# A change to a kernel

A Trainium2 kernel in Tile for eight cores. Each change is traced through the code before it is run; then its result is given, and at the end why.

## The inputs

From the reference program:

~~~python
kernel_name = 'mk_cond_seq_d2_seqx_r2_52c14e'
~~~

The reference program's inputs, by name, type and shape, before any split over the cores:

~~~text
x: bfloat16 [8, 512, 512]
cond_1024: bfloat16 [8, 512]
L0_cond_g1: bfloat16 [512]
L0_cond_w_ada1: bfloat16 [1024, 512]
L0_cond_b_ada1: bfloat16 [1024]
L0_cond_w_qkv: bfloat16 [1536, 512]
L0_cond_b_qkv: bfloat16 [1536]
L0_cond_w_proj: bfloat16 [512, 512]
L0_cond_b_proj: bfloat16 [512]
L0_cond_g2: bfloat16 [512]
L0_cond_w_ada2: bfloat16 [1024, 512]
L0_cond_b_ada2: bfloat16 [1024]
L0_cond_w_fc1: bfloat16 [2048, 512]
L0_cond_b_fc1: bfloat16 [2048]
L0_cond_w_fc2: bfloat16 [512, 2048]
L0_cond_b_fc2: bfloat16 [512]
L1_cond_norm1_w: bfloat16 [512]
L1_cond_film1_w: bfloat16 [512, 1024]
L1_cond_film1_b: bfloat16 [1024]
L1_cond_q_w: bfloat16 [512, 512]
L1_cond_q_b: bfloat16 [512]
L1_cond_k_w: bfloat16 [512, 512]
L1_cond_k_b: bfloat16 [512]
L1_cond_v_w: bfloat16 [512, 512]
L1_cond_v_b: bfloat16 [512]
L1_cond_proj_w: bfloat16 [512, 512]
L1_cond_proj_b: bfloat16 [512]
L1_cond_norm2_w: bfloat16 [512]
L1_cond_film2_w: bfloat16 [512, 1024]
L1_cond_film2_b: bfloat16 [1024]
L1_cond_mlp_w1: bfloat16 [512, 2048]
L1_cond_mlp_b1: bfloat16 [2048]
L1_cond_mlp_w2: bfloat16 [2048, 512]
L1_cond_mlp_b2: bfloat16 [512]
~~~

## The kernel

This version passes the check below. Parts that the changes do not touch are left out, as marked.

~~~python
from contextlib import ExitStack
from concourse import mybir
import concourse.bass as bass
AF = mybir.ActivationFunctionType
ALU = mybir.AluOpType
AX = mybir.AxisListType
BF = mybir.dt.bfloat16
F16 = mybir.dt.float16
F32 = mybir.dt.float32
I16 = mybir.dt.int16
ALL8 = ("core_a", "core_b", "hbm")
AB = ("core_a", "core_b")
GROUPS = [list(range(8))]
# ... lines 14 to 34 left out
def kernel(tc, ins, outs):
    nc = tc.nc
    out = outs[0]
    V, S, G, T = nc.vector, nc.scalar, nc.gpsimd, nc.tensor
    ET = mybir.EngineType
    L0 = lambda n: ins["L0_cond_" + n]
    L1 = lambda n: ins["L1_cond_" + n]
    with ExitStack() as es:
        es.enter_context(tc.manual_schedule())
        cp = es.enter_context(tc.sbuf_pool(name="cp", bufs=1))
        wp = es.enter_context(tc.sbuf_pool(name="wp", bufs=1))
        rp = es.enter_context(tc.sbuf_pool(name="rp", bufs=1))
# ... lines 47 to 52 stand in the diff
            return gp.tile([128, n], dt, name="g", tag="g")
        def load(eng, pool, shape, nm, ap):
            t = pool.tile(shape, BF, name=nm)
            eng.dma_start(out=t[:], in_=ap)
            return t
        wa1 = load(nc.sync, st, [128, 512], "wa1", L0("w_ada1")[:, :])
        cc_ = load(nc.scalar, cp, [8, 512], "cond", ins["cond_1024"][:, :])
        wqkv = load(nc.sync, st, [128, 768], "wqkv", L0("w_qkv")[:, :].rearrange("(p j) i -> p (j i)", j=6))
        ba1 = load(nc.scalar, cp, [8, 128], "ba1", L0("b_ada1")[:].partition_broadcast(8))
# ... lines 62 to 68 stand in the diff
            tc.add_manual_dep(dma.ins, inst.ins.name,
                              mybir.DependencyInfo(mybir.DependencyClass.Sync, mybir.DependencyReason.DATA),
                              reason="keep bulk loads behind a small exchange")
        idb = cp.tile([128, 128], BF, name="idb")
        idf = cp.tile([128, 128], F32, name="idf")
        idh = cp.tile([128, 128], F16, name="idh")
        onf = cp.tile([128, 128], F32, name="onf")
        onb = cp.tile([1, 128], BF, name="onb")
        G.memset(idf[:], 0.0)
        G.affine_select(out=idf[:], in_=idf[:], pattern=[[-1, 128]], compare_op=ALU.not_equal, fill=1.0, base=0,
# ... lines 79 to 82 left out
        V.tensor_copy(idh[:], idf[:])
        cnt = cp.tile([1, 6], F32, name="cnt")
        for i, n in enumerate((1024 * 512, 1536 * 512, 1024 * 512, 512 * 512, 2048 * 512, 2048 * 512)):
# ... lines 86 to 90 left out
        p1536 = cp.tile([128, 1], F32, name="p1536")
        V.memset(p1536[:], 1536.0)
# ... lines 93 to 101 left out
        def rstd_of(ss, n):
            ms = sp.tile([128, 4], F32, name="ms", tag="ms")
            G.tensor_scalar(out=ms[:, :n], in0=ss, scalar1=1e-6, scalar2=None, op0=ALU.add)
            rs = sp.tile([128, 4], F32, name="rstd", tag="rstd")
            G.tensor_tensor(out=rs[:, :n], in0=ms[:, :n], in1=mhalf[:, :n], op=ALU.pow)
            return rs
        def quant(xm, dst):
            m = sp.tile([128, 4], F32, name="qm", tag="qm")
            V.tensor_reduce(out=m[:, 0:1], in_=xm, axis=AX.X, op=ALU.max, apply_absolute_value=True)
            V.tensor_scalar(out=m[:, 1:2], in0=m[:, 0:1], scalar1=1e-5, scalar2=1.0 / 127, op0=ALU.max, op1=ALU.mult)
            V.reciprocal(m[:, 2:3], m[:, 1:2])
            y = wk_.tile([128, 512], F16, name="qy", tag="qy", bufs=3)
            V.tensor_scalar(out=y[:], in0=xm, scalar1=m[:, 2:3], scalar2=1536.0, op0=ALU.mult, op1=ALU.add)
            V.tensor_scalar(out=dst, in0=y[:], scalar1=1536.0, scalar2=m[:, 1:2], op0=ALU.subtract, op1=ALU.mult)
        def transpose4(src, dst, eng, pool=None):
            ps = (pool or gps)(BF)
            for k in range(4):
                T.transpose(ps[:, 128 * k:128 * k + 128], src[:, 128 * k:128 * k + 128], idb[:])
            v = ps[:].rearrange("p (k c) -> p k c", c=128)
            if eng is S:
                S.activation(dst, v, AF.Copy)
            else:
                V.tensor_copy(dst, v)
        def modq_a(xnt, A, B, E=V):
            xm = wk_.tile([128, 512], BF, name="xm", tag="xm", bufs=4)
# ... lines 127 to 144 stand in the diff
            V.tensor_tensor(out=xm[:], in0=xm[:], in1=B[:], op=ALU.add)
            xq = wk_.tile([128, 512], BF, name="xq", tag="xq", bufs=3)
            quant(xm[:], xq[:])
            transpose4(xq[:], dst, eng, pool)
        x1a = cp.tile([1, 8, 2], F32, name="x1a")
        x1b = cp.tile([1, 8, 4], F32, name="x1b")
        e1r = st.tile([1, 8, 128], BF, name="e1r")
        e2r = cp.tile([1, 8, 640], BF, name="e2r")
        w1_ = wp.tile([128, 8192], BF, name="w1", tag="w1")
        qkvT = w1_[:, 0:6144].rearrange("p (r f) -> p r f", r=8)
        projT = w1_[:, 6144:8192].rearrange("p (r f) -> p r f", r=8)
        fc1T = wp.tile([128, 8, 1024], BF, name="fc1T", tag="w2")
# ... lines 157 to 169 stand in the diff
                cc.wait_inc(cc.sems[i], inc, acquire=[acq])
            junk = st.tile([128, 1024], BF, name="junk")
            acc = st.tile([128, 2], F32, name="acc")
            accb = st.tile([128, 4], F32, name="accb")
            def sums(a, c0, n, dst, i):
                ps = sps()
                T.matmul(ps[0:1, 0:n], onf[:, 0:1], a[:, 0:n], start=True, stop=True)
                x = st.tile([1, 4], F32, name="x1s%d" % i)
                r = V.tensor_tensor(out=x[:, 0:n], in0=ps[0:1, 0:n], in1=cnt[:, c0:c0 + n], op=ALU.mult)
                share(dst[:], x[:, 0:n], i, dst[:])
                return r
            V.tensor_reduce(out=acc[:, 0:1], in_=wa1[:], axis=AX.X, op=ALU.add, apply_absolute_value=True)
            S.activation(junk[:, 0:768], wqkv[:], AF.Abs, accum_out=acc[:, 1:2])
            cm = st.tile([8, 4], F32, name="cm")
            V.tensor_reduce(out=cm[:, 0:1], in_=cc_[:], axis=AX.X, op=ALU.max, apply_absolute_value=True)
            V.tensor_scalar(out=cm[:, 1:2], in0=cm[:, 0:1], scalar1=1e-5, scalar2=1.0 / 127, op0=ALU.max, op1=ALU.mult)
            V.reciprocal(cm[:, 2:3], cm[:, 1:2])
            sent_a = sums(acc, 0, 2, x1a, 0)
            xt = rp.tile([128, 4, 512], BF, name="xt")
            for t in range(0, 4, 2):
                d = nc.sync.dma_start(out=xt[:, t:t + 2],
                                      in_=ins["x"][0].rearrange("(p t) f -> p t f", t=4)[:, t:t + 2])
                if t == 0:
                    after(d, sent_a)
            wq = load(nc.sync, st, [128, 512], "wq", L1("q_w")[:, :])
# ... lines 195 to 208 stand in the diff
                T.transpose(ps[:, 32 + 8 * k:40 + 8 * k], cc_[:, 128 * k:128 * k + 128], idb[0:8, 0:8])
            S.activation(junk[:], wf1[:], AF.Abs, accum_out=accb[:, 2:3])
            V.tensor_reduce(out=accb[:, 0:1], in_=wa2[:], axis=AX.X, op=ALU.add, apply_absolute_value=True)
            V.tensor_copy(cT[:].rearrange("p a k b -> p (a k b)"), ps[:, 0:64])
            V.tensor_reduce(out=accb[:, 1:2], in_=wpr[:], axis=AX.X, op=ALU.add, apply_absolute_value=True)
            V.tensor_reduce(out=accb[:, 3:4], in_=wf2[:], axis=AX.X, op=ALU.add, apply_absolute_value=True)
            sums(accb, 2, 4, x1b, 1)
            def scales(xr, n, nm):
                ps = sps()
                T.matmul(ps[:, 0:8 * n], onf[0:1, :], xr[:].rearrange("p r f -> p (r f)"), start=True, stop=True)
                isw = cp.tile([128, n], F32, name="isw" + nm)
                sw = cp.tile([128, n], F32, name="sw" + nm)
                V.tensor_reduce(out=isw[:], in_=ps[:, 0:8 * n].rearrange("p (r f) -> p f r", r=8), axis=AX.X,
                                op=ALU.add)
# ... lines 223 to 235 stand in the diff
            def tpevac(ps, nb, dst, eng):
                v = ps[:, 0:128 * nb].rearrange("p (j c) -> p j c", c=128)
                if eng is V:
                    V.tensor_scalar(out=dst, in0=v, scalar1=1536.0, scalar2=None, op0=ALU.subtract)
                else:
                    S.activation(dst, v, AF.Identity, bias=m1536[:, 0:1])
            ssx = st.tile([128, 4], F32, name="ssx")
            for t in range(4):
                S.activation(junk[:, 0:512], xt[:, t], AF.Square, scale=512 ** -0.5, accum_out=ssx[:, t:t + 1])
            iswa, swa = scales(x1a, 2, "a")
            a1T = st.tile([128, 4, 128], BF, name="a1T")
            pa = tpost(tern(wa1, swa[:, 0:1], 512, "a1"), 4)
            yq = tern(wqkv, swa[:, 1:2], 768, "qkv")
            tpevac(pa, 4, a1T[:], V)
            ps = sps()
            for k in range(4):
                T.matmul(ps[0:8, 0:128], cT[:, 0, k], a1T[:, k], start=(k == 0), stop=(k == 3))
            e1 = st.tile([8, 128], BF, name="e1")
            sent_e1 = V.scalar_tensor_tensor(out=e1[:], in0=ps[0:8, 0:128], scalar=iswa[0:8, 0:1], in1=ba1[:],
                                             op0=ALU.mult, op1=ALU.add)
            share(e1r[:], e1[:], 2, e1r[:], rearrange="R (S p) f -> S p R f")
            qkvS = st.tile([128, 768], BF, name="qkvS")
            tpevac(tpost(yq, 6), 6, qkvS[:].rearrange("p (c j) -> p j c", j=6), V)
            rx = rstd_of(ssx[:], 4)
            share(qkvT, qkvS[:], 3, w1_[:, 0:6144])
# ... lines 261 to 263 left out
            for nm, src, n in (
                ("bqk", L0("b_qkv")[0:1024], 8), ("bf1", L0("b_fc1")[:], 16), ("mb1", L1("mlp_b1")[:], 16),
                ("n1", L1("norm1_w")[:], 4), ("n2", L1("norm2_w")[:], 4), ("qb", L1("q_b")[:], 4),
                ("vb", L1("v_b")[:], 4),
            ):
                d = nc.sync.dma_start(out=stg[r0:r0 + n, :], in_=src.rearrange("(r c) -> r c", c=128))
                if r0 == 0:
                    after(d, sent_e1)
                rows[nm] = r0
# ... lines 273 to 306 stand in the diff
                a = cp.tile([128, 512], BF, name="modA" + nm)
                V.scalar_tensor_tensor(out=a[:], in0=ps[:], scalar=1.0, in1=gb[:], op0=ALU.add, op1=ALU.mult)
                ps = pool()
                T.matmul(ps[:], onb[0:1, :], er[:, 4:8, 0:128], start=True, stop=True)
                b = cp.tile([128, 512], BF, name="modB" + nm)
                if eng is S:
                    S.activation(b[:], ps[:], AF.Copy)
# ... lines 314 to 338 stand in the diff
            kT = rp.tile([128, 4, 512], BF, name="kT", tag="d")
            vv = rp.tile([128, 4, 512], BF, name="vv", tag="e")
            isa = lambda i: iswa[:, i:i + 1]
            isb = lambda i: iswb[:, i:i + 1]
            def proj_q(g, hf):
                tk = slice(256 * hf, 256 * hf + 256)
                ps = gps(n=256)
                for k in range(4):
                    T.matmul(ps[:], WQ[:, k, 128 * g:128 * g + 128], xdT[:, k, tk], start=(k == 0), stop=(k == 3))
                V.tensor_scalar(out=qT[:, g, tk], in0=ps[:], scalar1=isa(1), scalar2=col("bqk", g), op0=ALU.mult,
                                op1=ALU.add)
            def proj_k(g):
                ps = gps()
                for k in range(4):
                    T.matmul(ps[:], WQ[:, k, 512 + 128 * g:640 + 128 * g], xdT[:, k], start=(k == 0), stop=(k == 3))
                    if k == 1:
# ... lines 355 to 417 stand in the diff
            yield
            fcol = []
            for i, nm in ((0, "n1"), (1, "n2")):
                ps = gps()
                for r in range(8):
                    T.matmul(ps[:, r:r + 1], e2r[:, r, 128 + 128 * i:256 + 128 * i], onb[0:1, 0:1], start=True,
                             stop=True)
                f = cp.tile([128, 8], F32, name="fcol%d" % i)
                V.scalar_tensor_tensor(out=f[:, 0:4], in0=ps[:, 0:4], scalar=1.0, in1=vec[:, rows[nm]:rows[nm] + 4],
                                       op0=ALU.add, op1=ALU.mult)
                V.tensor_copy(f[:, 4:8], ps[:, 4:8])
                fcol.append(f)
                yield
            ps = gps()
            T.matmul(ps[:], onb[0:1, :], e2r[:, 0:2, 384:640], start=True, stop=True)
            bvp = cp.tile([128, 512], BF, name="bvp")
            V.tensor_copy(bvp[:], ps[:])
            ucol = cp.tile([128, 4], F32, name="ucol")
            V.tensor_copy(ucol[:].rearrange("p (h t) -> p h t", h=2), aw[:, 0:2, 256:258])
            late.update(A2=A2, B2=B2, fcol=fcol, bvp=bvp, ucol=ucol)
        late = {}
        res = es.enter_context(tc.sbuf_pool(name="res", bufs=10, reuse_waits="tile"))
        oT = [rp.tile([128, 4, 256], BF, name="oT%d" % i, tag="f%d" % i) for i in range(2)]
        zs = [cp.tile([128, 256], BF, name="zs%d" % i) for i in range(2)]
        odT = rp.tile([128, 4, 512], BF, name="odT", tag="a")
        x1, x2, x3 = [None] * 4, [None] * 4, [None] * 4
        xdT2 = rp.tile([128, 4, 512], BF, name="xdT2", tag="b")
        SC0 = 32 ** -0.5
        def sumsq(x):
            j = wk_.tile([128, 512], BF, name="sqj", tag="qj")
            ss = sp.tile([128, 1], F32, name="ss", tag="ss")
            S.activation(j[:], x[:], AF.Square, scale=512 ** -0.5, accum_out=ss[:])
            return rstd_of(ss[:], 1)
        def attn_out(t, pool):
            hf, tk = t // 2, slice(128 * (t % 2), 128 * (t % 2) + 128)
            pz = pool(BF)
            T.transpose(pz[:, 0:128], zs[hf][:, tk], idb[:])
# ... lines 455 to 458 left out
            G.tensor_tensor(out=xb[:], in0=xt[:, t], in1=bpb[:], op=ALU.add)
            rz = sp.tile([128, 4, 4], F32, name="rz", tag="rz")
            zv = pz[:, 0:128].rearrange("p (h r) -> p r h", h=4)
            V.reciprocal(rz[:, :, 0:2], zv[:, 0:4, 2:4])
            V.reciprocal(rz[:, :, 2:4], zv[:, 0:4, 0:2])
            ot = wk_.tile([128, 512], BF, name="ot", tag="ot")
            V.tensor_tensor(out=ot[:].rearrange("p (a d) -> p a d", d=32), in0=ps[:].rearrange("p (a d) -> p a d", d=32),
                            in1=rz[:].rearrange("p g h -> p (g h)").unsqueeze(2).to_broadcast([128, 16, 32]),
                            op=ALU.mult)
            V.tensor_tensor(out=ot[:], in0=ot[:], in1=bvb[:], op=ALU.add)
            oq = wk_.tile([128, 512], BF, name="oq", tag="oq")
            quant(ot[:], oq[:])
            yield
            transpose4(oq[:], odT[:, :, 128 * t:128 * t + 128], V, pool)
            yield
# ... lines 474 to 477 left out
            V.scalar_tensor_tensor(out=x1[t][:], in0=ps[:], scalar=isb(1), in1=xb[:], op0=ALU.mult, op1=ALU.add)
            yield
            rs = sumsq(x1[t])
            yield
            xn1 = wk_.tile([128, 512], BF, name="xn1", tag="xn1")
            V.tensor_scalar(out=xn1[:], in0=x1[t][:], scalar1=rs[:, 0:1], scalar2=None, op0=ALU.mult)
            G.tensor_tensor(out=x1[t][:], in0=x1[t][:], in1=bf2b[:], op=ALU.add)
            xm = modq_a(xn1[:], late["A2"], late["B2"])
            xq = wk_.tile([128, 512], BF, name="xq", tag="xq", bufs=3)
# ... lines 487 to 495 stand in the diff
        P = {}
        def scores(e):
            hf, g, kp, pr = units[e]
            sc = ap_.tile([128, 2, 2, 256], F32, name="sc", tag="sc")
            for kt in range(2):
                for j in range(2):
                    h = 32 * (2 * pr + j)
                    k0 = 128 * (2 * kp + kt)
                    T.matmul(sc[:, j, kt], kT[h:h + 32, g, k0:k0 + 128], qT[h:h + 32, g, 256 * hf:256 * hf + 256],
                             start=True, stop=True)
            P[e] = pp.tile([128, 2, 2, 256], BF, name="pt", tag="pt")
            S.activation(P[e][:], sc[:], AF.Exp, scale=SC0)
        pacc = {}
        def av(e):
            hf, g, kp, pr = units[e]
            if kp == 0 and pr == 0:
                pacc["o"] = op_.tile([128, 256], F32, name="po", tag="po")
                if g == 0:
                    pacc["z"] = op_.tile([128, 256], F32, name="pz", tag="pz")
            po, pz = pacc["o"], pacc["z"]
            for k2 in range(2):
                kt = 2 * kp + k2
                for j in range(2):
                    h = 2 * pr + j
                    T.matmul(po[32 * h:32 * h + 32, :], vv[:, kt, 128 * g + 32 * h:128 * g + 32 * h + 32], P[e][:, j, k2],
                             start=(kt == 0), stop=(kt == 3))
                for j in range(2):
                    z = 32 * ((2 * pr + j + 2) % 4)
                    T.matmul(pz[z:z + 32, :], selz[:, g], P[e][:, j, k2], start=(kt == 0 and g == 0),
                             stop=(kt == 3 and g == 3))
            if (kp, pr) == (1, 1):
                V.tensor_copy(oT[hf][:, g], po[:])
                if g == 3:
                    V.tensor_copy(zs[hf][:], pz[:])
        nrm = cp.tile([16, 4], F32, name="nrm")
        def norms(src, n, i, c):
# ... lines 532 to 534 left out
            V.tensor_reduce(out=nrm[:, i:i + 1], in_=ps[:, 0:n], axis=AX.X, op=ALU.max)
        sqs = {}
        def square(src, g, c):
            if (src, g) not in sqs:
                sqs[src, g] = pp.tile([128, 512], BF, name="sq", tag="sq", bufs=8)
            G.tensor_tensor(out=sqs[src, g][:, c], in0=(qT, kT)[src][:, g, c], in1=(qT, kT)[src][:, g, c], op=ALU.mult)
        def guard_flag(hf):
            c = slice(256 * hf, 256 * hf + 256)
            norms(0, 256, 0, c)
            yield
            if hf == 0:
                norms(1, 512, 1, slice(0, 512))
                yield
            V.tensor_tensor(out=nrm[:, 2:3], in0=nrm[:, 0:1], in1=nrm[:, 1:2], op=ALU.mult)
            ps = gp.tile([1, 16], F32, name="g", tag="g")
            T.transpose(ps[:], nrm[:, 2:3], idf[0:16, 0:16])
            V.tensor_reduce(out=nrm[0:1, 3:4], in_=ps[:], axis=AX.X, op=ALU.max)
            flag = cp.tile([1, 1], mybir.dt.int32, name="flag%d" % hf)
            V.tensor_scalar(out=flag[:], in0=nrm[0:1, 3:4], scalar1=64.0 * 64.0 * 32.0, scalar2=None, op0=ALU.is_gt)
            late["flag", hf] = flag
        def true_max(hf):
# ... lines 556 to 558 left out
            with tc.If(fl > 0, preferred_fallthrough_block=False):
                V.memset(zs[hf][:], 1.0)
                with tc.For_i(0, 4) as g, tc.For_i(0, 2) as t:
                    qg = fb.tile([128, 128], BF, name="qg", tag="qg")
                    V.tensor_copy(qg[:], flat(qT)[:, bass.ds(g * 512 + t * 128 + 256 * hf, 128)])
                    kg = fb.tile([128, 512], BF, name="kg", tag="kg")
                    V.tensor_copy(kg[:], flat(kT)[:, bass.ds(g * 512, 512)])
                    vg = fb.tile([128, 4, 128], BF, name="vg", tag="vg")
                    V.tensor_copy(vg[:], vv[:, :, bass.ds(g * 128, 128)])
                    og = fb.tile([128, 128], BF, name="og", tag="og")
                    for h in range(4):
                        hp = slice(32 * h, 32 * h + 32)
                        ps = gps()
                        T.matmul(ps[:], qg[hp, :], kg[hp, :], start=True, stop=True)
                        m = fb.tile([128, 4], F32, name="fm", tag="fm")
                        V.tensor_reduce(out=m[:, 0:1], in_=ps[:], axis=AX.X, op=ALU.max)
                        V.tensor_scalar(out=m[:, 1:2], in0=m[:, 0:1], scalar1=-SC0, scalar2=None, op0=ALU.mult)
                        p = fb.tile([128, 512], BF, name="fp", tag="fp")
                        S.activation(p[:], ps[:], AF.Exp, bias=m[:, 1:2], scale=SC0, accum_out=m[:, 2:3])
                        V.reciprocal(m[:, 3:4], m[:, 2:3])
                        V.tensor_scalar(out=p[:], in0=p[:], scalar1=m[:, 3:4], scalar2=None, op0=ALU.mult)
                        pT = fb.tile([128, 4, 128], BF, name="fpT", tag="fpT")
                        transpose4(p[:], pT[:], V)
                        po = gps(n=128)
                        for kt in range(4):
                            T.matmul(po[hp, :], vg[:, kt, 32 * h:32 * h + 32], pT[:, kt], start=(kt == 0),
                                     stop=(kt == 3))
                        V.tensor_copy(og[hp, :], po[hp, :])
                    V.tensor_copy(flat(oT[hf])[:, bass.ds(g * 256 + t * 128, 128)], og[:])
        def seq(*fs):
            for f in fs:
                r = f()
                if r is not None:
                    yield from r
# ... lines 593 to 607 stand in the diff
                26: [o1], 27: [o0], 28: [o1], 29: [o0, o1]}
        n = len(units)
        for e in range(n):
            hf, g, kp, pr = units[e]
            if e == 14:
                proj_q(0, 1)
                square(0, 0, qb)
            if e + 1 < n:
# ... lines 616 to 626 stand in the diff
            if e == 26:
                gB = guard_flag(1)
                next(gB)
            if e == 28:
                next(gB, None)
        av(n - 1)
        for f in (fillB, o0, o1):
            for _ in f:
                pass
        true_max(1)
        att.close()
        A2, B2, fcol, bvp, ucol = (late[k] for k in ("A2", "B2", "fcol", "bvp", "ucol"))
        g6 = es.enter_context(tc.psum_pool(name="g6", bufs=6, reuse_waits="tile"))
        hp_ = es.enter_context(tc.sbuf_pool(name="hp", bufs=1, reuse_waits="tile"))
# ... lines 641 to 647 left out
        def fc(hf, W, src, bias, scale, absmax):
            tk = slice(256 * hf, 256 * hf + 256)
            hT[hf] = hp_.tile([128, 16, 256], BF, name="hT", tag="hT%d" % hf)
            if absmax:
                tr = trs[hf] = hp_.tile([128, 4, 256], BF, name="tr", tag="tr", bufs=2)
            for j in range(16):
# ... lines 654 to 656 left out
                if scale is None:
                    S.activation(hT[hf][:, j], ps[:], AF.Gelu, bias=col(bias, j))
                else:
                    S.activation(hT[hf][:, j], ps[:], AF.Gelu, bias=col(bias, j), scale=scale)
                if absmax and j % 4 == 3:
                    ab = tr
                    if j > 3:
                        ab = hp_.tile([128, 4, 256], BF, name="ab", tag="ab", bufs=2)
# ... lines 665 to 724 left out
        def l1_tt(hf):
            tk = slice(256 * hf, 256 * hf + 256)
            for g in range(4):
# ... lines 728 to 731 left out
                S.activation(TT[:, g, tk], ps[:], AF.Identity, bias=ucol[:, g:g + 1])
        def l1_vp(t):
# ... lines 734 to 737 left out
            S.activation(vp[:, t], ps[:], AF.Copy)
            G.tensor_tensor(out=x2[t][:], in0=x2[t][:], in1=bvp[:], op=ALU.add)
        def l1_attn(t):
# ... lines 741 to 743 left out
            sc = 512 ** -0.5
            m = sp.tile([128, 4], F32, name="am", tag="am")
            V.tensor_reduce(out=m[:, 0:1], in_=ps[:], axis=AX.X, op=ALU.max)
            V.tensor_scalar(out=m[:, 1:2], in0=m[:, 0:1], scalar1=-sc, scalar2=None, op0=ALU.mult)
            p = wk_.tile([128, 512], BF, name="p1", tag="p1")
            S.activation(p[:], ps[:], AF.Exp, bias=m[:, 1:2], scale=sc, accum_out=m[:, 2:3])
            yield
            V.reciprocal(m[:, 3:4], m[:, 2:3])
            pT = wk_.tile([128, 4, 128], BF, name="pT", tag="pT")
            transpose4(p[:], pT[:], V)
            yield
            po = gps6()
            for kt in range(4):
                T.matmul(po[:], pT[:, kt], vp[:, kt], start=(kt == 0), stop=(kt == 3))
            x3[t] = res.tile([128, 512], F32, name="res", tag="res")
            V.scalar_tensor_tensor(out=x3[t][:], in0=po[:], scalar=m[:, 3:4], in1=x2[t][:], op0=ALU.mult, op1=ALU.add)
        def mlp1_out(t):
            hf, i = t // 2, t % 2
            ps = gps6()
            for j in range(16):
                T.matmul(ps[:], hT[hf][:, j, 128 * i:128 * i + 128], m2[:, j], start=(j == 0), stop=(j == 15))
                if j % 4 == 3:
# ... lines 766 to 779 stand in the diff
                for g, at in others:
                    for a in at:
                        if a == i:
                            next(g, None)
                i += 1
            for g, at in others:
                for a in at:
                    if a >= i:
                        next(g, None)
        o2, o3 = attn_out(2, gps6), attn_out(3, gps6)
        next(o2)
        next(o3)
        go(fc(0, F1, xdT2, "bf1", isb(2), True), (o2, (5, 7, 8, 10, 15)), (o3, (7, 9, 10, 13, 16)))
        for f in (o2, o3):
            for _ in f:
                pass
        for h in range(2):
            nc.sync.dma_start(out=m1[:, :, 1024 * h:1024 * h + 1024],
                              in_=L1("mlp_w1")[:, 1024 * h:1024 * h + 1024].rearrange("(k p) f -> p k f", p=128))
        hA, hB = hquant(0), hquant(1)
        go(fc(1, F1, xdT2, "bf1", isb(2), True), (hA, (0, 2, 3, 4, 5, 6, 7)))
        for _ in hA:
            pass
        for h in range(2):
            nc.sync.dma_start(out=m2[:, 8 * h:8 * h + 8],
                              in_=L1("mlp_w2")[1024 * h:1024 * h + 1024, :].rearrange("(k p) f -> p k f", p=128))
        go(fc2(0), (hB, (0, 1, 2, 2, 3, 3, 3)))
        for _ in hB:
            pass
        fm = [filmed(x2[0], 0, hT1, fcol[0])]
        go(fc2(1), (fm[0], (0, 2)))
        fm.append(filmed(x2[1], 1, hT1, fcol[0]))
        go(fc2(2), (fm[0], (0,)), (fm[1], (0, 2)))
        fm.append(filmed(x2[2], 2, hT1, fcol[0]))
        go(fc2(3), (fm[1], (0,)), (fm[2], (0, 2)))
        fm.append(filmed(x2[3], 3, hT1, fcol[0]))
        next(fm[3])
        for _ in fm[0], fm[1]:
            for _ in _:
                pass
        l1_tt(0)
        for _ in fm[2]:
# ... lines 822 to 824 left out
        for _ in fm[3]:
# ... lines 826 to 858 left out
        for _ in mlp1_out(0):
            pass
        for _ in mlp1_out(1):
            pass
        for _ in fc(1, m1, hT2, "mb1", None, False):
            pass
        for _ in mlp1_out(2):
            pass
        for _ in mlp1_out(3):
            pass
~~~

## The check

Each version is built for the chip and then run in the instruction-level simulator with its race detector on. The run must end, and the outputs must be finite and agree with the reference within bounds. A version can fail by a data race, a semaphore race, a deadlock, NaN or inf, wrong values, a read of memory that it has not written, or a refusal by the build. The simulator fills memory that was never written with NaN and refuses most reads of bytes that still belong to an earlier tile. Tile gives a tile its slot at its first write; tiles of one tag take their slots in the order in which the code first writes them, while other ready work may be reordered; a deadlock over slots is found when the kernel is built. The race detector takes semaphore waits and drains, with what follows from them, as order. Queue order serves between TensorE's matmuls and transposes, except in the row-tile case below; on another engine it does not order a compute instruction's write after an earlier compute instruction's read, whatever the distance. It also counts as data races, when nothing orders them, two engines on one PSUM bank and 32-partition quadrant, reads included; two matmuls from different row tiles of one tiling mode into one bank and quadrant; and two Pool instructions in which different Q7 cores both read or both write the same 16 partitions, the cores being counted from each operand's start partition. A wait on an engine's compute instruction covers its earlier compute instructions. Most reads of SBUF or PSUM bytes last written under another tensor's name are refused, padding included.

## Change 1, to the kernel above

~~~diff
--- before.py
+++ after.py
@@ -47,6 +47,10 @@
         sp = es.enter_context(tc.sbuf_pool(name="sp", bufs=8))
         wk_ = es.enter_context(tc.sbuf_pool(name="wk", bufs=2))
         gp = es.enter_context(tc.psum_pool(name="gp", bufs=2))
+        att = ExitStack()
+        ap_ = att.enter_context(tc.psum_pool(name="ap", bufs=2))
+        op_ = att.enter_context(tc.psum_pool(name="op", bufs=1))
+        s2 = es.enter_context(tc.sbuf_pool(name="s2", bufs=1))
         ss_ = ExitStack()
         st = ss_.enter_context(tc.sbuf_pool(name="st", bufs=1))
         def gps(dt=F32, n=512):
@@ -62,7 +66,7 @@
         wa2 = load(nc.sync, st, [128, 512], "wa2", L0("w_ada2")[:, :])
         wpr = load(nc.sync, st, [128, 256], "wpr", L0("w_proj")[:, :].rearrange("(p j) i -> p (j i)", j=2))
         wf1 = load(nc.sync, st, [128, 1024], "wf1", L0("w_fc1")[:, :].rearrange("(p j) i -> p (j i)", j=8))
-        wf2 = load(nc.sync, st, [128, 1024], "wf2", L0("w_fc2")[:, :].rearrange("(p j) i -> p (j i)", j=4))
+        wf2 = load(nc.sync, s2, [128, 1024], "wf2", L0("w_fc2")[:, :].rearrange("(p j) i -> p (j i)", j=4))
         def brow(nm, ap):
             return load(nc.sync, cp, [128, 512], nm, ap.partition_broadcast(128))
         def after(dma, inst):
@@ -127,18 +131,6 @@
             E.tensor_tensor(out=xm[:], in0=xnt, in1=A[:], op=ALU.mult)
             E.tensor_tensor(out=xm[:], in0=xm[:], in1=B[:], op=ALU.add)
             return xm
-        def modq_b(xm):
-            m = sp.tile([128, 4], F32, name="qm", tag="qm")
-            V.tensor_reduce(out=m[:, 0:1], in_=xm[:], axis=AX.X, op=ALU.max, apply_absolute_value=True)
-            V.tensor_scalar(out=m[:, 1:2], in0=m[:, 0:1], scalar1=1e-5, scalar2=1.0 / 127, op0=ALU.max, op1=ALU.mult)
-            V.reciprocal(m[:, 2:3], m[:, 1:2])
-            y = wk_.tile([128, 512], F16, name="qy", tag="qy", bufs=3)
-            S.activation(y[:], xm[:], AF.Identity, scale=m[:, 2:3], bias=p1536[:, 0:1])
-            return y, m
-        def modq_c(y, m):
-            xq = wk_.tile([128, 512], BF, name="xq", tag="xq", bufs=3)
-            V.tensor_scalar(out=xq[:], in0=y[:], scalar1=1536.0, scalar2=m[:, 1:2], op0=ALU.subtract, op1=ALU.mult)
-            return xq
         def modq(xnt, A, B, dst, eng, pool=None):
             xm = wk_.tile([128, 512], BF, name="xm", tag="xm", bufs=4)
             V.tensor_tensor(out=xm[:], in0=xnt, in1=A[:], op=ALU.mult)
@@ -157,13 +149,18 @@
         fc2T = wp.tile([128, 8, 1024], BF, name="fc2T", tag="w3")
         aw = wp.tile([128, 8, 520], BF, name="aw")
         xdT = rp.tile([128, 4, 512], BF, name="xdT", tag="b")
-        with ss_, tc.psum_pool(name="stp", bufs=6) as stp, tc.collective(
+        turn = [0]
+        def sps(dt=F32, n=512):
+            turn[0] += 1
+            pool, tag = ((ap_, "sc"), (op_, "po"), (ap_, "sc"), (op_, "pz"))[turn[0] % 4]
+            return pool.tile([128, n], dt, name="sps", tag=tag)
+        cstack = ExitStack()
+        cc = cstack.enter_context(tc.collective(
             replica_groups=GROUPS,
             shared_outs=[x1a[:], x1b[:], e1r[:], e2r[:], w1_[:], fc1T[:], fc2T[:], aw[:]],
             sems=9,
-        ) as cc:
-            def sps(dt=F32, n=512):
-                return stp.tile([128, n], dt, name="sps", tag="sps")
+        ))
+        with ss_:
             def share(dst, src, i, acq, **kw):
                 kw = kw or dict(repeat="R p f -> S p R f")
                 inc = cc.remote_dma_broadcast_einops(dst, src, remote_sem=cc.sems[i], **kw)
@@ -195,14 +192,14 @@
             wv = load(nc.sync, st, [128, 512], "wv", L1("v_w")[:, :])
             g1b = brow("g1b", L0("g1")[:])
             wk = load(nc.sync, st, [128, 2, 512], "wk", L1("k_w")[:, :].rearrange("(t p) d -> p t d", p=128))
-            wpj = load(nc.sync, st, [128, 4, 256], "wpj", L1("proj_w")[:, :].rearrange("(k p) o -> p k o", p=128))
-            fl1 = load(nc.sync, st, [128, 4, 128], "fl1", L1("film1_w")[:, :].rearrange("(k p) o -> p k o", p=128))
-            fl2 = load(nc.sync, st, [128, 4, 128], "fl2", L1("film2_w")[:, :].rearrange("(k p) o -> p k o", p=128))
+            wpj = load(nc.sync, s2, [128, 4, 256], "wpj", L1("proj_w")[:, :].rearrange("(k p) o -> p k o", p=128))
+            fl1 = load(nc.sync, s2, [128, 4, 128], "fl1", L1("film1_w")[:, :].rearrange("(k p) o -> p k o", p=128))
+            fl2 = load(nc.sync, s2, [128, 4, 128], "fl2", L1("film2_w")[:, :].rearrange("(k p) o -> p k o", p=128))
             cqh = st.tile([8, 512], F16, name="cqh")
             cq = st.tile([8, 512], BF, name="cq")
             V.tensor_scalar(out=cqh[:], in0=cc_[:], scalar1=cm[:, 2:3], scalar2=1536.0, op0=ALU.mult, op1=ALU.add)
             V.tensor_scalar(out=cq[:], in0=cqh[:], scalar1=1536.0, scalar2=cm[:, 1:2], op0=ALU.subtract, op1=ALU.mult)
-            cT = st.tile([128, 2, 4, 8], BF, name="cT")
+            cT = s2.tile([128, 2, 4, 8], BF, name="cT")
             ps = sps(BF)
             for k in range(4):
                 T.transpose(ps[:, 8 * k:8 * k + 8], cq[:, 128 * k:128 * k + 128], idb[0:8, 0:8])
@@ -223,13 +220,13 @@
                 V.tensor_scalar(out=isw[:], in0=isw[:], scalar1=1e-5, scalar2=None, op0=ALU.max)
                 V.reciprocal(sw[:], isw[:])
                 return isw, sw
-            def tern(w, sc, n, nm):
-                y = st.tile([128, n], F16, name="y" + nm)
+            def tern(w, sc, n, nm, pool=st):
+                y = pool.tile([128, n], F16, name="y" + nm)
                 V.tensor_scalar(out=y[:], in0=w[:], scalar1=sc, scalar2=1536.0, op0=ALU.mult, op1=ALU.add)
                 V.tensor_scalar(out=y[:], in0=y[:], scalar1=1537.0, scalar2=1535.0, op0=ALU.min, op1=ALU.max)
                 return y
             def tpost(y, nb):
-                ps = stp.tile([128, 1024], F16, name="sps", tag="sps")
+                ps = sps(F16, 1024)
                 for j in range(nb):
                     T.transpose(ps[:, 128 * j:128 * j + 128], y[:, 128 * j:128 * j + 128], idh[:])
                 return ps
@@ -273,34 +270,28 @@
                 r0 += n
             bb = {}
             for nm, ap in (("ba2", L0("b_ada2")), ("fb1", L1("film1_b")), ("fb2", L1("film2_b"))):
-                bb[nm] = load(nc.sync, st, [8, 128], nm, ap[:].partition_broadcast(8))
-            pbh = load(nc.sync, st, [8, 256], "pbh", L1("proj_b")[:].partition_broadcast(8))
+                bb[nm] = load(nc.sync, s2, [8, 128], nm, ap[:].partition_broadcast(8))
+            pbh = load(nc.sync, s2, [8, 256], "pbh", L1("proj_b")[:].partition_broadcast(8))
             g2b = brow("g2b", L0("g2")[:])
             bvb = brow("bvb", L0("b_qkv")[1024:1536])
             bpb = brow("bpb", L0("b_proj")[:])
             bf2b = brow("bf2b", L0("b_fc2")[:])
             mb2b = brow("mb2b", L1("mlp_b2")[:])
             def tpb(srcs, nm):
-                ps = stp.tile([128, 1024], BF, name="sps", tag="sps")
+                ps = sps(BF, 1024)
                 for j, s in enumerate(srcs):
                     T.transpose(ps[:, 128 * j:128 * j + 128], s, idb[:])
-                r = st.tile([128, 128 * len(srcs)], BF, name=nm)
+                r = s2.tile([128, 128 * len(srcs)], BF, name=nm)
                 S.activation(r[:], ps[:, 0:128 * len(srcs)], AF.Copy)
                 return r
             blk = lambda w, k: w[:, 128 * k:128 * k + 128]
             wqT = tpb([blk(wq, k) for k in range(4)], "wqT")
             wvT = tpb([blk(wv, k) for k in range(4)], "wvT")
-            xn = rp.tile([128, 4, 512], BF, name="xn", tag="a")
-            for t in range(4):
-                S.activation(xn[:, t], xt[:, t], AF.Copy, scale=rx[:, t:t + 1])
             iswb, swb = scales(x1b, 4, "b")
             projS = st.tile([128, 256], BF, name="projS")
             ypr = tern(wpr, swb[:, 1:2], 256, "pr")
+            ppr = tpost(ypr, 2)
             ya2 = tern(wa2, swb[:, 0:1], 512, "a2")
-            yf1 = tern(wf1, swb[:, 2:3], 1024, "f1")
-            ppr = tpost(ypr, 2)
-            tpevac(ppr, 2, projS[:].rearrange("p (c j) -> p j c", j=2), S)
-            share(projT, projS[:], 4, w1_[:, 6144:8192])
             def modrows(er, gb, nm, pool, eng):
                 ps = pool()
                 T.matmul(ps[:], onb[0:1, :], er[:, 0:4, 0:128], start=True, stop=True)
@@ -314,25 +305,59 @@
                 else:
                     V.tensor_copy(b[:], ps[:])
                 return a, b
-            def fin(t, xq):
-                transpose4(xq[:], xdT[:, :, 128 * t:128 * t + 128], S)
-            A1, B1 = modrows(e1r, g1b, "1", sps, S)
+            xn = rp.tile([128, 4, 512], BF, name="xn", tag="a")
+            for t in range(2):
+                S.activation(xn[:, t], xt[:, t], AF.Copy, scale=rx[:, t:t + 1])
+            A1, B1 = modrows(e1r, g1b, "1", gps, S)
+            for t in (3, 2):
+                S.activation(xn[:, t], xt[:, t], AF.Copy, scale=rx[:, t:t + 1])
+            tpevac(ppr, 2, projS[:].rearrange("p (c j) -> p j c", j=2), S)
+            share(projT, projS[:], 4, w1_[:, 6144:8192])
             pa2 = tpost(ya2, 4)
-            a2T = st.tile([128, 4, 128], BF, name="a2T")
+            a2T = s2.tile([128, 4, 128], BF, name="a2T")
             tpevac(pa2, 4, a2T[:], S)
             wkT = tpb([wk[:, t, 128 * k:128 * k + 128] for k in range(4) for t in range(2)], "wkT")
-            pf1 = tpost(yf1, 8)
-            xm3 = modq_a(xn[:, 3], A1, B1, G)
-            xm = [modq_a(xn[:, t], A1, B1) for t in range(2)]
-            ym = [modq_b(xm[0])]
-            ym.append(modq_b(xm[1]))
-            xm.append(modq_a(xn[:, 2], A1, B1))
-            fin(0, modq_c(*ym[0]))
-            ym.append(modq_b(xm[2]))
-            fin(1, modq_c(*ym[1]))
-            ym.append(modq_b(xm3))
-            fin(2, modq_c(*ym[2]))
-            fin(3, modq_c(*ym[3]))
+            xm = [wk_.tile([128, 512], BF, name="xm", tag="xm", bufs=4) for _ in range(4)]
+            mq = [sp.tile([128, 3, 2], F32, name="mq", tag="mq") for _ in range(2)]
+            ym = [None] * 4
+            def mul_a(t, E=V):
+                E.tensor_tensor(out=xm[t][:], in0=xn[:, t], in1=A1[:], op=ALU.mult)
+            def add_b(t, E=V):
+                E.tensor_tensor(out=xm[t][:], in0=xm[t][:], in1=B1[:], op=ALU.add)
+            def amax(t):
+                V.tensor_reduce(out=mq[t // 2][:, 0, t % 2:t % 2 + 1], in_=xm[t][:], axis=AX.X, op=ALU.max,
+                                apply_absolute_value=True)
+            def step(p):
+                V.tensor_scalar(out=mq[p][:, 1], in0=mq[p][:, 0], scalar1=1e-5, scalar2=1.0 / 127, op0=ALU.max,
+                                op1=ALU.mult)
+            def inv(p):
+                V.reciprocal(mq[p][:, 2], mq[p][:, 1])
+                for t in (2 * p, 2 * p + 1):
+                    ym[t] = wk_.tile([128, 512], F16, name="qy", tag="qy", bufs=3)
+                    S.activation(ym[t][:], xm[t][:], AF.Identity, scale=mq[p][:, 2, t % 2:t % 2 + 1], bias=p1536[:, 0:1])
+            def fin(t):
+                xq = wk_.tile([128, 512], BF, name="xq", tag="xq", bufs=3)
+                V.tensor_scalar(out=xq[:], in0=ym[t][:], scalar1=1536.0, scalar2=mq[t // 2][:, 1, t % 2:t % 2 + 1],
+                                op0=ALU.subtract, op1=ALU.mult)
+                transpose4(xq[:], xdT[:, :, 128 * t:128 * t + 128], S)
+            mul_a(3, G)
+            add_b(3, G)
+            mul_a(0)
+            mul_a(1)
+            add_b(0)
+            add_b(1)
+            amax(0)
+            amax(1)
+            step(0)
+            mul_a(2)
+            inv(0)
+            add_b(2)
+            amax(2)
+            amax(3)
+            fin(0)
+            step(1)
+            fin(1)
+            inv(1)
             WQ = qkvT.rearrange("p (k h) c -> p k (h c)", h=2)
             WP = projT.rearrange("p (k h) c -> p k (h c)", h=2)
             qT = rp.tile([128, 4, 512], BF, name="qT", tag="c")
@@ -355,63 +380,83 @@
                         yield
                 V.tensor_scalar(out=kT[:, g], in0=ps[:], scalar1=isa(1), scalar2=col("bqk", 4 + g), op0=ALU.mult,
                                 op1=ALU.add)
-            def proj_v(t):
-                ps = sps()
+            def proj_v(t, ps):
                 for k in range(4):
                     T.matmul(ps[:], xdT[:, k, 128 * t:128 * t + 128], WQ[:, k, 1024:1536], start=(k == 0),
                              stop=(k == 3))
-                return ps
-            ps = sps(BF)
+            def evac_v(t, ps):
+                V.tensor_scalar(out=vv[:, t], in0=ps[:], scalar1=isa(1), scalar2=None, op0=ALU.mult)
+            ps = gps(BF)
             T.transpose(ps[:, 0:56], stg[:], idb[0:56, 0:56])
             vec = cp.tile([128, 56], F32, name="vec")
             V.tensor_copy(vec[:], ps[:, 0:56])
             vqb = cp.tile([128, 8], BF, name="vqb")
             V.tensor_copy(vqb[:], ps[:, 48:56])
             col = lambda nm, i: vec[:, rows[nm] + i:rows[nm] + i + 1]
+            vps = [op_.tile([128, 512], F32, name="vps", tag=tg) for tg in ("po", "pz")]
+            proj_v(0, vps[0])
+            fin(2)
+            proj_v(1, vps[1])
+            fin(3)
             proj_q(0, 0)
+            evac_v(0, vps[0])
             for _ in proj_k(0):
                 pass
+            yf1 = tern(wf1, swb[:, 2:3], 1024, "f1")
+            evac_v(1, vps[1])
             fc1S = st.tile([128, 1024], BF, name="fc1S")
-            tpevac(pf1, 8, fc1S[:].rearrange("p (c j) -> p j c", j=8), S)
+            tpevac(tpost(yf1, 8), 8, fc1S[:].rearrange("p (c j) -> p j c", j=8), S)
             share(fc1T[:], fc1S[:], 6, fc1T[:])
-            for t in range(4):
-                ps = proj_v(t)
-                V.tensor_scalar(out=vv[:, t], in0=ps[:], scalar1=isa(1), scalar2=None, op0=ALU.mult)
-            e2 = st.tile([8, 640], BF, name="e2")
-            ps = sps()
+            for t, tg in ((2, "po"), (3, "pz")):
+                ps = op_.tile([128, 512], F32, name="vps", tag=tg)
+                proj_v(t, ps)
+                evac_v(t, ps)
+        def exchange2():
+            e2 = s2.tile([8, 640], BF, name="e2")
+            ps = gps()
             for k in range(4):
                 T.matmul(ps[0:8, 0:128], cT[:, 0, k], a2T[:, k], start=(k == 0), stop=(k == 3))
             V.scalar_tensor_tensor(out=e2[:, 0:128], in0=ps[0:8, 0:128], scalar=iswb[0:8, 0:1], in1=bb["ba2"][:],
                                    op0=ALU.mult, op1=ALU.add)
-            for i, (fw, fb) in enumerate(((fl1, "fb1"), (fl2, "fb2"))):
-                ps = sps()
+            ps = gps()
+            for i, (fw, fb_) in enumerate(((fl1, "fb1"), (fl2, "fb2"))):
                 for k in range(4):
-                    T.matmul(ps[0:8, 0:128], cT[:, 1, k], fw[:, k], start=(k == 0), stop=(k == 3))
-                V.tensor_tensor(out=e2[:, 128 + 128 * i:256 + 128 * i], in0=ps[0:8, 0:128], in1=bb[fb][:], op=ALU.add)
-            vrep = st.tile([128, 4, 8], BF, name="vrep")
+                    T.matmul(ps[0:8, 128 * i:128 * i + 128], cT[:, 1, k], fw[:, k], start=(k == 0), stop=(k == 3))
+                V.tensor_tensor(out=e2[:, 128 + 128 * i:256 + 128 * i], in0=ps[0:8, 128 * i:128 * i + 128],
+                                in1=bb[fb_][:], op=ALU.add)
+            vrep = s2.tile([128, 4, 8], BF, name="vrep")
             V.tensor_copy(vrep[:], vqb[:, 4:8].unsqueeze(2).to_broadcast([128, 4, 8]))
-            ps = sps()
+            yield
+            ps = gps()
             for k in range(4):
                 T.matmul(ps[0:8, 0:256], vrep[:, k], wpj[:, k], start=(k == 0), stop=(k == 3))
             V.tensor_tensor(out=e2[:, 384:640], in0=ps[0:8, 0:256], in1=pbh[:], op=ALU.add)
             share(e2r[:], e2[:], 5, e2r[:], rearrange="R (S p) f -> S p R f")
-            fc2S = st.tile([128, 2, 512], BF, name="fc2S")
-            tpevac(tpost(tern(wf2, swb[:, 3:4], 1024, "f2"), 8), 8, fc2S[:].rearrange("p k (c j) -> p j k c", j=4), S)
+        def share_fc2():
+            yf2 = tern(wf2, swb[:, 3:4], 1024, "f2", s2)
+            yield
+            fc2S = s2.tile([128, 2, 512], BF, name="fc2S")
+            ps = gps(F16, 1024)
+            for j in range(8):
+                T.transpose(ps[:, 128 * j:128 * j + 128], yf2[:, 128 * j:128 * j + 128], idh[:])
+            tpevac(ps, 8, fc2S[:].rearrange("p k (c j) -> p j k c", j=4), V)
             share(fc2T[:], fc2S[:].rearrange("p k f -> p (k f)"), 7, fc2T[:])
-            aws = st.tile([128, 520], BF, name="aws")
+        def share_aw():
+            aws = s2.tile([128, 520], BF, name="aws")
             G.memset(aws[:, 258:264], 0.0)
-            ps = sps()
+            ps = gps()
             for k in range(4):
                 T.matmul(ps[:, 0:256], blk(wqT, k), wkT[:, 256 * k:256 * k + 256], start=(k == 0), stop=(k == 3))
             for t in range(2):
                 for k in range(4):
                     T.matmul(ps[:, 256 + t:257 + t], wkT[:, 256 * k + 128 * t:256 * k + 128 * t + 128], vqb[:, k:k + 1],
                              start=(k == 0), stop=(k == 3))
-            S.activation(aws[:, 0:258], ps[:, 0:258], AF.Copy)
-            ps = sps()
+            V.tensor_copy(aws[:, 0:258], ps[:, 0:258])
+            yield
+            ps = gps()
             for k in range(4):
                 T.matmul(ps[:, 0:256], blk(wvT, k), wpj[:, k], start=(k == 0), stop=(k == 3))
-            S.activation(aws[:, 264:520], ps[:, 0:256], AF.Copy)
+            V.tensor_copy(aws[:, 264:520], ps[:, 0:256])
             share(aw[:], aws[:], 8, aw[:])
         def second_rows():
             A2, B2 = modrows(e2r, g2b, "2", gps, V)
@@ -487,9 +532,6 @@
             quant(xm[:], xq[:])
             yield
             transpose4(xq[:], xdT2[:, :, 128 * t:128 * t + 128], V, pool)
-        att = ExitStack()
-        ap_ = att.enter_context(tc.psum_pool(name="ap", bufs=2, reuse_waits="tile"))
-        op_ = att.enter_context(tc.psum_pool(name="op", bufs=1, reuse_waits="tile"))
         pp = att.enter_context(tc.sbuf_pool(name="pp", bufs=4, reuse_waits="tile"))
         fb = att.enter_context(tc.sbuf_pool(name="fb", bufs=1, reuse_waits="tile"))
         units = [(hf, g, kp, pr) for hf in range(2) for g in range(4) for kp in range(2) for pr in range(2)]
@@ -593,15 +635,18 @@
                 yield
         scores(0)
         qa, qb = slice(0, 256), slice(256, 512)
-        fill = {}
-        fillA = seq(*sum(([lambda g=g: proj_k(g), lambda g=g: (proj_q(g, 0), square(0, g, qa), square(1, g, qb),
-                                                                square(1, g, qa))[0]]
-                          for g in range(1, 4)), []),
-                    second_rows, lambda: guard_flag(0))
+        rows2 = second_rows()
+        def kq(g):
+            for _ in proj_k(g):
+                pass
+            yield
+            proj_q(g, 0)
+            square(0, g, qa)
+            square(1, g, slice(0, 512))
+        fillA = seq(lambda: kq(1), lambda: exchange2(), lambda: kq(2), share_fc2, lambda: kq(3), share_aw,
+                    lambda: guard_flag(0))
         square(0, 0, qa)
         square(1, 0, slice(0, 512))
-        for g in range(1, 4):
-            pass
         fillB = seq(*[lambda g=g: (proj_q(g, 1), square(0, g, qb))[0] for g in range(1, 4)])
         o0, o1 = attn_out(0, gps), attn_out(1, gps)
         plan = {16: [o0, o1], 17: [fillB], 18: [fillB], 20: [o0], 21: [o0], 22: [o1, o0], 23: [o1, fillB], 24: [o1], 25: [o0],
@@ -616,11 +661,15 @@
                 scores(e + 1)
             if e < 16:
                 next(fillA, None)
+            if e in (13, 14, 15):
+                next(rows2, None)
             if e > 0:
                 av(e - 1)
             if e == 16:
-                for _ in fillA:
-                    pass
+                for f in (fillA, rows2):
+                    for _ in f:
+                        pass
+                cstack.close()
                 true_max(0)
             for f in plan.get(e, ()):
                 next(f, None)
@@ -766,14 +815,15 @@
                     yield
             ot = wk_.tile([128, 512], BF, name="fo", tag="fo")
             V.tensor_tensor(out=ot[:], in0=ps[:], in1=x3[t][:], op=ALU.add)
-            ga = hp_.tile([128, 8, 512], BF, name="ga", tag="ga", bufs=2)
-            with tc.collective(replica_groups=GROUPS, shared_outs=[ga[:]], sems=1) as c2:
-                inc = c2.remote_dma_broadcast_einops(ga[:], ot[:], remote_sem=c2.sems[0],
+            ga = gab[:, t % 2]
+            with tc.collective(replica_groups=GROUPS, shared_outs=[ga], sems=1) as c2:
+                inc = c2.remote_dma_broadcast_einops(ga, ot[:], remote_sem=c2.sems[0],
                                                      repeat="R p f -> S p R f")
-                c2.wait_inc(c2.sems[0], inc, acquire=[ga[:]])
-            nc.sync.dma_start(out=out.rearrange("b (p t) f -> p b t f", t=4)[:, :, t], in_=ga[:])
+                c2.wait_inc(c2.sems[0], inc, acquire=[ga])
+            nc.sync.dma_start(out=out.rearrange("b (p t) f -> p b t f", t=4)[:, :, t], in_=ga)
         m1 = wp.tile([128, 4, 2048], BF, name="m1", tag="w1")
         m2 = wp.tile([128, 16, 512], BF, name="m2", tag="w2")
+        gab = wp.tile([128, 2, 8, 512], BF, name="gab", tag="w3")
         def go(main, *others):
             i = 0
             for _ in main:
~~~

### Trace

1. The hunks in order.
 - ap (tag sc, 2 bufs) and op (po, pz, 1 buf) open at the start, without `reuse_waits="tile"`. A long-lived SBUF pool s2 opens below st.
 - wf2 moves to s2. modq_b and modq_c go.
 - stp goes; `sps` rotates over sc, po, sc, pz. The collective moves to `cstack`.
 - wpj, fl1, fl2 and cT move to s2. `tern` takes a pool, `tpost` uses sps.
 - The biases, tpb results and a2T move to s2. xn, A1 and the quantisation are reordered with new mq tiles.
 - V projections use po/pz. The tail becomes the generators exchange2, share_fc2 and share_aw.
 - fillA is rebuilt, rows2 runs at e = 13 to 15, and `cstack.close()` comes at e = 16.
 - ga becomes halves of gab, tag w3.

2. PSUM space. A sc tile `[128, 2, 2, 256]` F32 is 4096 B, two banks; two of them take four. po and pz take one each, gp two: 8 in all. An sps tile is 2048 B at most, as `[128, 1024]` F16. It fits.

3. Does the rotation wait on a tile whose reader is issued later? turn starts at 0, and index 1 is po. Calls: 1 sums po, 2 cT sc, 3 sums pz, 4 scales sc, 5 pa po, 6 e1 sc, 7 yq pz, 8 wqT sc, 9 wvT po, 10 scales sc, 11 ppr pz, 12 pa2 sc, 13 wkT po, 14 yf1 sc. Call 9 needs call 5, whose tpevac precedes call 6. ppr stays in pz until its tpevac, which precedes pa2; the next pz writer is vps[1], after that. wkT is evacuated inside `tpb`, before vps[0]. The third vps takes po after `evac_v(0, vps[0])`, the fourth pz after `evac_v(1, vps[1])`, and av's first po follows `evac_v(t, ps)`. No cycle.

4. Does a reused bank expose old bytes? sums reads `ps[0:1, 0:n]`, scales `ps[:, 0:8 * n]`, tpb `0:128 * len(srcs)`: each what its own matmuls wrote. share_aw reads 0:258; columns 0 to 255, 256 and 257 are written. Nothing stale is read.

5. Quantisation. mq is `[128, 3, 2]`. amax(0) and amax(1) fill row 0, step(0) row 1, inv(0) row 2; for pair 1, amax(2) and amax(3) both precede step(1). xn[3] is produced by S before `mul_a(3, G)`. qy has three buffers: inv(0) takes two, inv(1) a third and a fourth. The fourth needs ym[0], whose only reader is in fin(0), issued before inv(1). Four xm tiles have four slots. Pool's operands are in SBUF on equal partitions; a [128,1] fp32 scale on ScalarE is legal.

6. V projections. proj_v(0) and proj_v(1) read tokens 0 to 255, written by fin(0) and fin(1), issued earlier. proj_q(0, 0) follows and needs the same tokens; proj_k(0) needs all four and follows fin(3). col needs vec, copied before vps.

7. Which st tiles outlive `with ss_`? exchange2 reads cT, a2T, bb, fl1, fl2, wpj, pbh (s2), vqb and iswb (cp). share_fc2 reads wf2 and passes s2 for y. share_aw reads wqT, wvT, wkT, wpj (s2). All survive. The loop variable is now `fb_`, and the pool name fb stays intact.

8. e1r is still `st.tile` while the collective listing it in shared_outs closes only at e = 16. Could a peer write those bytes after pp or fb has them? Each core broadcasts e1 once, and `cc.wait_inc(cc.sems[i], inc, acquire=[acq])` collects the increments with `acq = e1r[:]`. modrows reads e1r after that, and the pool's release follows the accessors. No second broadcast targets e1r. What collective closing does with an acquired output in a closed pool is not printed; no failure follows from the lines.

9. fillA, with seq's own yield after each function. e = 0: proj_k(1); e = 1: proj_q(1); e = 2, 3: exchange2; 4, 5: kq(2); 6, 7: share_fc2; 8, 9: kq(3); 10, 11: share_aw; 12 to 14: guard_flag(0). scores(4) is issued at e = 3, after kq(1) at e = 1; scores(8) at e = 7 after e = 5; scores(12) at e = 11 after e = 9. The norms at e = 12 and 13 read squares made by e = 9. All operands are produced beforehand.

10. rows2 at e = 13, 14, 15 reads e2r, sent at e = 3, and its remainder reads aw, sent at e = 11. At e = 16 both generators drain, so `late` holds A2, B2 and flag 0 before `cstack.close()` and true_max(0). All nine shares (0 to 8) are issued before the close, each semaphore once. No semaphore is shared by two exchanges.

11. exchange2 puts both film products in one bank: VectorE reads columns 0 to 127, then a matmul with start writes 128 to 255. A PSUM collision? The Trainium skill counts any two engines on one bank and quadrant, but the two accesses lie in one tile, and Tile serializes same-bank pairs of engines within a tensor. The second start clears only bits, as the PSUM page states, and the first product is complete. Sound.

12. gab is 2 × 8 × 512 × 2 = 16384 B, equal to fc2T's 8 × 1024 × 2. The tile() call precedes fc2's reads, but the slot comes at first write, in mlp1_out(0), after fc2(3). For t = 2 the half gab[:, 0] is rewritten by peers while the t = 0 output DMA may still be reading. The new collective lists `shared_outs=[ga]`, so readiness for that half depends on the earlier accessor of those bytes; dependencies on tile access cover the DMA, and the peers wait for the ready signals. Halves 0 and 1 are disjoint. The exact release lies inside the builder, a small residue.

13. SBUF space. s2 keeps about 19 KiB for the rest of the kernel: wf2, wpj, wkT, yf2 and fc2S at 2 KiB each, about seven further items near 1 KiB, and small ones. hp loses ga's 16 KiB, so the late phase grows by about 3 KiB. The attention phase grows by the full 19 KiB, but pp and fb (roughly 16 and 5 KiB) are smaller than the old hp with hT, tr, ab and ga. The total cannot be formed from the printed lines. SBUF pools still nest: s2, st, then res, pp, fb after st closes, and att.close() frees pp and fb from the top.

14. Weighing. No certain fault emerged. What remains is builder behaviour over e1r's closed pool, the SBUF total, and the reuse of gab[:, 0]. The riskiest new access is the t = 2 peer write into gab[:, 0]; `shared_outs=[ga]` closes it by ordering it after the earlier output DMA. The forecast is that the version passes.

Verdict before the run: it passes the check (chance of passing: 71 in 100).

### Result

The version passed the check.

## Why change 1 passed

A near version read memory that it had not written, or went out of bounds:

~~~text
concourse.bass_interp.WorkerFailure: Worker process crashed during simulation: 1 (exit code 1), 2 (exit code 1), 3 (exit code 1), 4 (exit code 1), 5 (exit code 1), 6 (exit code 1), 7 (exit code 1), 8 (exit code 1)
Worker 1 raised RuntimeError: Attempt to read data for sbuf tensor qT_447 (id: 95) accessed memory that's uninitialized
(The other workers' errors are in this exception's `raised`, and on stderr.)
~~~

From that version to this one:

~~~diff
--- before.py
+++ after.py
@@ -638,5 +638,6 @@
         rows2 = second_rows()
         def kq(g):
-            yield from proj_k(g)
+            for _ in proj_k(g):
+                pass
             yield
             proj_q(g, 0)
~~~

The version could most easily have broken in the pacing of `fillA`. The main loop issues `scores(e + 1)` before `next(fillA, None)`, so at e = 7 `scores(8)`, the first unit with g = 2, reads `qT` and `kT` for g = 2 before that trip's filler step.

In `kq`, `for _ in proj_k(g): pass` drains the projection's inner yield, so `kq` costs two steps, counting the yield that `seq` adds after each function. kq(1) takes e = 0, 1, `exchange2` e = 2, 3, and kq(2) e = 4, 5. `proj_q(2, 0)` is therefore written at e = 5, two trips before its reader.

The near version's `yield from proj_k(g)` passes the inner yield on, so each `kq` costs three steps. kq(1) then takes 0 to 2, `exchange2` 3 and 4, kq(2) 5 to 7. `kT` for g = 2 is finished at step 6, but `proj_q(2, 0)` comes only at step 7, after `scores(8)` in the same trip.

The message names `qT_447` as uninitialized, which fits; it does not name the instruction, so `scores(8)` is likely. The code's issue order decides it: Tile makes a reader wait for writes traced earlier, not later. The simulator's refusal of a read of memory that was never written exposes it.

On a chip. No chip run of this version is shown, and a pass in the simulator leaves that open.

The trace in hindsight. The forecast was right. Step 9 decided it: "scores(8) at e = 7 after e = 5" recounts correctly, and the near version fails at just that margin. Step 14 nevertheless ranked gab[:, 0] as the riskiest access; the near version's run exposed the filler pacing instead.

The recount agrees: 14 `sps` calls, 8 PSUM banks, s2 at 19168 B, gab and fc2T at 16384 B each.

Steps 8, 12 and 13 left doubts about builder behaviour and space. The pass settles that this build accepts e1r's closed pool, that the space fits, and that the detector reports no race on gab[:, 0]. For e1r and gab, `wait_inc` executes nothing by default; it makes this core's later accesses of the acquired buffers wait.

To carry over. When producer work is moved into generators that a loop steps, count every yield, those of inner generators and of the sequencing helper included. Check that each producer's step is issued before its first reader, including the order of the two calls within one trip.
